# Projection phase of the Mamba block: shared results alternate between two PSUM pairs, scalar, vector and DMA queues are reordered, and the scan phase's start is released by narrower waits

A Trainium2 kernel in raw Bass, reviewed for correctness before it was run.

## The reference

~~~python
import numpy as np
import jax
import jax.numpy as jnp
def _softmax(x, axis=-1):
    return jax.nn.softmax(x, axis=axis)
def _gelu(x):
    return jax.nn.gelu(x, approximate=True)
def _silu(x):
    return jax.nn.silu(x)
def _sigmoid(x):
    return jax.nn.sigmoid(x)
def _layernorm(x, axis=-1, eps=1e-05):
    m = jnp.mean(x, axis=axis, keepdims=True)
    v = jnp.var(x, axis=axis, keepdims=True)
    return (x - m) / jnp.sqrt(v + eps)
def _scatter_add(tgt, idx, src, axis=0):
    return tgt.at[idx].add(src)
def _segment_sum(src, seg, n):
    return jax.ops.segment_sum(src, seg, n)
kernel_name = 'mk_adaln_d1_jaxref_r8_ff7227'
def setup_inputs(seed: int=0):
    np.random.seed(seed)
    _w = jnp.asarray
    def _L0_attn_setup():
        import jax, jax.numpy as jnp
        import numpy as np
        B_, L_, DM, DIN, DXB, DS, DC, DTR = (2, 512, 256, 512, 128, 16, 4, 128)
        key = jax.random.key(seed)
        ks = jax.random.split(key, 12)
        s = lambda k, shape, sc=0.02: jax.random.normal(k, shape, jnp.float32) * sc
        dt = jnp.exp(jax.random.uniform(ks[9], (DIN,), jnp.float32) * (np.log(0.1) - np.log(0.001)) + np.log(0.001))
        bdt = dt + jnp.log(-jnp.expm1(-dt))
        A_log = jnp.log(jnp.tile(jnp.arange(1, DS + 1, dtype=jnp.float32), (DIN, 1)))
        return {'hidden_states': jax.random.normal(ks[0], (B_, L_, DM), jnp.float32), 'Wx': s(ks[1], (DXB, DM)), 'bx': jnp.zeros((DXB,), jnp.float32), 'Wz': s(ks[2], (DIN, DM)), 'bz': jnp.zeros((DIN,), jnp.float32), 'conv_w': s(ks[3], (DIN, 1, DC), 0.2), 'conv_b': jnp.zeros((DIN,), jnp.float32), 'WB': s(ks[4], (DXB, DM)), 'WC': s(ks[5], (DIN, DM)), 'Wdt_down': s(ks[6], (DTR, DM)), 'Wdt': s(ks[7], (DIN, DTR), DTR ** (-0.5)), 'bdt': bdt, 'A_log': A_log, 'D': jnp.ones((DIN,), jnp.float32), 'Wout': s(ks[8], (DM, DIN)), 'bout': jnp.zeros((DM,), jnp.float32)}
    _L0_attn_in = _L0_attn_setup()
    def _L0_ffn_setup():
        import jax, jax.numpy as jnp
        import numpy as np
        NUM_EXPERTS = 8
        TOP_K = 2
        EMB = 256
        MLP = 512
        B, S = (4, 128)
        key = jax.random.key(seed)
        ks = jax.random.split(key, 5)
        scale_x = 1.0
        return {'x': jax.random.normal(ks[0], (B, S, EMB), dtype=jnp.float32), 'gate_kernel': jax.random.normal(ks[1], (EMB, NUM_EXPERTS), dtype=jnp.float32) / np.sqrt(EMB), 'w0_kernel': jax.random.normal(ks[2], (NUM_EXPERTS, EMB, MLP), dtype=jnp.float32) / np.sqrt(EMB), 'w1_kernel': jax.random.normal(ks[3], (NUM_EXPERTS, EMB, MLP), dtype=jnp.float32) / np.sqrt(EMB), 'wo_kernel': jax.random.normal(ks[4], (NUM_EXPERTS, MLP, EMB), dtype=jnp.float32) / np.sqrt(MLP)}
    _L0_ffn_in = _L0_ffn_setup()
    _L0_c = _w((lambda *s: np.random.randn(*s).astype(np.float32) * 0.05)(2, 256))
    _L0_wmod = _w((lambda *s: np.random.randn(*s).astype(np.float32) * 0.05)(256, 6 * 256) * 256 ** (-0.5))
    _d = {'L0_attn_hidden_states': _L0_attn_in['hidden_states'], 'L0_attn_Wx': _L0_attn_in['Wx'], 'L0_attn_bx': _L0_attn_in['bx'], 'L0_attn_Wz': _L0_attn_in['Wz'], 'L0_attn_bz': _L0_attn_in['bz'], 'L0_attn_conv_w': _L0_attn_in['conv_w'], 'L0_attn_conv_b': _L0_attn_in['conv_b'], 'L0_attn_WB': _L0_attn_in['WB'], 'L0_attn_WC': _L0_attn_in['WC'], 'L0_attn_Wdt_down': _L0_attn_in['Wdt_down'], 'L0_attn_Wdt': _L0_attn_in['Wdt'], 'L0_attn_bdt': _L0_attn_in['bdt'], 'L0_attn_A_log': _L0_attn_in['A_log'], 'L0_attn_D': _L0_attn_in['D'], 'L0_attn_Wout': _L0_attn_in['Wout'], 'L0_attn_bout': _L0_attn_in['bout'], 'L0_ffn_gate_kernel': _L0_ffn_in['gate_kernel'], 'L0_ffn_w0_kernel': _L0_ffn_in['w0_kernel'], 'L0_ffn_w1_kernel': _L0_ffn_in['w1_kernel'], 'L0_ffn_wo_kernel': _L0_ffn_in['wo_kernel'], 'L0_c': _L0_c, 'L0_wmod': _L0_wmod}
    _x0 = _d['L0_attn_hidden_states']
    _d['L0_attn_hidden_states'] = jax.random.normal(jax.random.fold_in(jax.random.key(seed), 1), (2, 1024, 256), dtype=_x0.dtype)
    del _x0
    return _d
def reference(L0_attn_hidden_states, L0_attn_Wx, L0_attn_bx, L0_attn_Wz, L0_attn_bz, L0_attn_conv_w, L0_attn_conv_b, L0_attn_WB, L0_attn_WC, L0_attn_Wdt_down, L0_attn_Wdt, L0_attn_bdt, L0_attn_A_log, L0_attn_D, L0_attn_Wout, L0_attn_bout, L0_ffn_gate_kernel, L0_ffn_w0_kernel, L0_ffn_w1_kernel, L0_ffn_wo_kernel, L0_c, L0_wmod):
    def _L0_attn_ref(hidden_states, Wx, bx, Wz, bz, conv_w, conv_b, WB, WC, Wdt_down, Wdt, bdt, A_log, D, Wout, bout):
        import jax, jax.numpy as jnp
        import numpy as np
        B_, L_, DM, DIN, DXB, DS, DC, DTR = (2, 512, 256, 512, 128, 16, 4, 128)
        b, l, dm = hidden_states.shape
        din, ds = A_log.shape
        dxb = Wx.shape[0]
        nBh = dxb // ds
        nCh = din // ds
        ng = nCh // nBh
        ch = din // nCh
        x = hidden_states @ Wx.T + bx
        z = hidden_states @ Wz.T + bz
        A = -jnp.exp(A_log)
        Bm = (hidden_states @ WB.T).reshape(b, l, nBh, ds)
        Bm = jnp.repeat(Bm, ng, axis=2)
        Cm = (hidden_states @ WC.T).reshape(b, l, nCh, ds)
        dt_lin = hidden_states @ Wdt_down.T @ Wdt.T + bdt
        delta = jax.nn.softplus(dt_lin + bdt)
        x = jnp.repeat(x.reshape(b, l, nBh, ds), ng, axis=2).reshape(b, l, din)
        xc = x.transpose(0, 2, 1)
        xc = jax.lax.conv_general_dilated(xc, conv_w, (1,), [(DC - 1, 0)], dimension_numbers=('NCH', 'OIH', 'NCH'), feature_group_count=din)
        u = jax.nn.silu(xc + conv_b[None, :, None]).transpose(0, 2, 1)
        u_t = u.transpose(1, 0, 2)
        d_t = delta.transpose(1, 0, 2)
        B_t = Bm.transpose(1, 0, 2, 3)
        C_t = Cm.transpose(1, 0, 2, 3)
        def step(h, inp):
            ut, dt_, bt, ct = inp
            dA = jnp.exp(dt_[..., None] * A)
            dBu = ((dt_ * ut).reshape(b, nCh, ch, 1) * bt[:, :, None, :]).reshape(b, din, ds)
            h = dA * h + dBu
            y = (h.reshape(b, nCh, ch, ds) * ct[:, :, None, :]).sum(-1).reshape(b, din)
            return (h, y)
        h0 = jnp.zeros((b, din, ds), hidden_states.dtype)
        _, ys = jax.lax.scan(step, h0, (u_t, d_t, B_t, C_t))
        y = ys.transpose(1, 0, 2)
        y = (y + u * D) * jax.nn.silu(z)
        return y @ Wout.T + bout
    def _L0_ffn_ref(x, gate_kernel, w0_kernel, w1_kernel, wo_kernel):
        import jax, jax.numpy as jnp
        import numpy as np
        NUM_EXPERTS = 8
        TOP_K = 2
        EMB = 256
        MLP = 512
        B, S = (4, 128)
        gate_logits = jnp.einsum('bsd,de->bse', x, gate_kernel)
        top_k_weights, top_k_indices = jax.lax.top_k(gate_logits, TOP_K)
        top_k_weights = jax.nn.softmax(top_k_weights.astype(jnp.float32), axis=-1).astype(x.dtype)
        one_hot = jax.nn.one_hot(top_k_indices, NUM_EXPERTS, dtype=x.dtype)
        combine = jnp.einsum('bsk,bske->bse', top_k_weights, one_hot)
        h0 = jnp.einsum('bsd,edm->bsem', x, w0_kernel)
        h1 = jnp.einsum('bsd,edm->bsem', x, w1_kernel)
        inter = jax.nn.silu(h0) * h1
        out = jnp.einsum('bse,bsem,emd->bsd', combine, inter, wo_kernel)
        return out
    x = L0_attn_hidden_states
    mod = (_silu(L0_c) @ L0_wmod).reshape(L0_c.shape[0], 6, 1, -1)
    sa, ca, ga, sb, cb, gb = (mod[:, 0], mod[:, 1], mod[:, 2], mod[:, 3], mod[:, 4], mod[:, 5])
    ga = (2 * (ga >= 0) - 1) * jnp.maximum(jnp.abs(ga), 0.25)
    gb = (2 * (gb >= 0) - 1) * jnp.maximum(jnp.abs(gb), 0.25)
    h = _layernorm(x, axis=-1) * (1 + ca) + sa
    x = x + ga * _L0_attn_ref(h, L0_attn_Wx, L0_attn_bx, L0_attn_Wz, L0_attn_bz, L0_attn_conv_w, L0_attn_conv_b, L0_attn_WB, L0_attn_WC, L0_attn_Wdt_down, L0_attn_Wdt, L0_attn_bdt, L0_attn_A_log, L0_attn_D, L0_attn_Wout, L0_attn_bout)
    h = _layernorm(x, axis=-1) * (1 + cb) + sb
    x = x + gb * _L0_ffn_ref(h, L0_ffn_gate_kernel, L0_ffn_w0_kernel, L0_ffn_w1_kernel, L0_ffn_wo_kernel)
    return x
_drawn_inputs = setup_inputs
def setup_inputs(seed=0):
    import zlib
    import numpy as np
    out = dict(_drawn_inputs(seed))
    spreads = {'L0_attn_bx': (0.0, 0.8),
     'L0_attn_bz': (0.0, 0.8),
     'L0_attn_conv_b': (0.0, 0.8),
     'L0_attn_D': (1.0, 0.6),
     'L0_attn_bout': (0.0, 2.0)}
    factors = {'L0_attn_Wx': 8.0,
     'L0_attn_Wz': 8.0,
     'L0_attn_conv_w': 8.0,
     'L0_attn_WB': 8.0,
     'L0_attn_WC': 8.0,
     'L0_attn_Wdt_down': 8.0,
     'L0_attn_Wdt': 8.0,
     'L0_attn_bdt': 8.0,
     'L0_attn_A_log': 8.0,
     'L0_attn_Wout': 8.0,
     'L0_ffn_gate_kernel': 8.0,
     'L0_ffn_w0_kernel': 8.0,
     'L0_ffn_w1_kernel': 8.0,
     'L0_ffn_wo_kernel': 8.0}
    for name, (base, spread) in spreads.items():
        noise = np.random.default_rng([zlib.crc32(name.encode()), seed]).standard_normal(out[name].shape)
        drawn = base * np.exp(spread * noise) if base else spread * noise
        out[name] = jnp.asarray(drawn.astype(out[name].dtype))
    for name, factor in factors.items():
        out[name] = (out[name] * factor).astype(out[name].dtype)
    return out
~~~

## The kernel before

This version passed the check below.

Parts that the change does not touch are left out, as marked.

~~~python
from contextlib import ExitStack
import numpy as np
import concourse.bass as bass
from concourse import mybir
F32 = mybir.dt.float32
BF16 = mybir.dt.bfloat16
U32 = mybir.dt.uint32
I32 = mybir.dt.int32
ALU = mybir.AluOpType
ACT = mybir.ActivationFunctionType
AX = mybir.AxisListType
P = 128
NB = 2
L = 1024
DM = 256
DIN = 512
DXB = 128
DS = 16
DC = 4
NE = 8
MLP = 512
T = NB * L
NT = T // P
NTB = L // P
KD = DM // P
CH = DIN // P
HF = 512
BLK = P // DS
GRP = 64
NBK = GRP // BLK
NG = NB * DIN // GRP
PARTS = 3
KM = MLP // P
LAG = 3
NS = (2 * T - NE) // P + NE
EPS = 1e-5
BX, CB, BDT, DD, BZ, CW, AL = 0, CH, 2 * CH, 3 * CH, 4 * CH, 5 * CH, 5 * CH + CH * DC
NCOL = AL + DIN // BLK
CI8, CIS, CYW, CTRI = P, P + NE, P + NE + NS, P + NE + NS + 2 * P - BLK
SPAIRS = (NS - 3) // 2
ZS = 3
assert NS % 2 and NS % ZS == 0
def adaln_mamba_moe(nc, x, cols, rows, consts, sels, cT, wmod, wx, wz, wB, wC, wdd, wdt, wout, gate, w0, w1, wo, out):
    ctx = ExitStack()
    with ctx:
        def sb(name, shape, dt=F32):
            return ctx.enter_context(nc.sbuf_tensor(name, shape, dt))
        def sem(name):
            return ctx.enter_context(nc.semaphore(name))
        xs_dram = nc.dram_tensor("expert_in_scratch", (NS * P, DM), F32, kind="Internal").ap()
        ys_dram = nc.dram_tensor("expert_out_scratch", (NS * P, DM), F32, kind="Internal").ap()
        parts_dram = nc.dram_tensor("parts_scratch", (2, NB * DIN // 32, PARTS, 32, L), BF16, kind="Internal").ap()
        C_dram = nc.dram_tensor("C_scratch", (NB * DIN, L), F32, kind="Internal").ap()
        sz_dram = nc.dram_tensor("silu_z_scratch", (NB * DIN, L), F32, kind="Internal").ap()
        B_dram = nc.dram_tensor("B_scratch", (NB * DXB, L), F32, kind="Internal").ap()
        PS = ctx.enter_context(nc.psum_tensor("PS", [P, 8, HF], F32))
        x_tok = sb("x_tok", [P, NT, DM])
        hT = sb("hT", [P, KD, T])
        uT = sb("uT", [P, NB * CH, L])
        col = sb("col", [P, NCOL])
        bdt2 = sb("bdt2", [P, CH])
        negA = sb("negA", [P, NB, DIN // BLK])
# ... lines 63 to 84 left out
        Y = sb("Y", [P, NB * CH * L])
        POOL = 20 * 1024
        pool = sb("pool", [P, POOL])
        def carve(area, size):
            at = [0]
            def take(n, dt=F32):
                words = n if dt is not BF16 else n // 2
                a = area[:, at[0]:at[0] + words]
                at[0] += words
                assert at[0] <= size, at[0]
                return a if dt is F32 else a.bitcast(dt)
            return take
        take = carve(Y, NB * CH * L)
        xn = take(2 * 4 * DM).rearrange("p (r t n) -> p r t n", r=2, t=4)
# ... lines 99 to 169 left out
        xn_done, turned, h_done = sem("xn_done"), sem("turned"), sem("h_done")
        six_mm, six_copied, x_mm, dt_mm = (sem(n) for n in ("six_mm", "six_copied", "x_mm", "dt_mm"))
        xpad_done, u_done, conv_step = sem("xpad_done"), sem("u_done"), sem("conv_step")
        sp_abs, sp_exp, sp_w, sp_ln, sp_k, sp_sub, sp_min = (
            sem(n) for n in ("sp_abs", "sp_exp", "sp_w", "sp_ln", "sp_k", "sp_sub", "sp_min"))
        dt_free, delta_done, du_done = sem("dt_free"), sem("delta_done"), sem("du_done")
        hi_done, r1_done, mid_done, lo_done = (sem(n) for n in ("hi_done", "r1_done", "mid_done", "lo_done"))
        parts_out = [sem(f"parts_out{r}") for r in range(4)]
        B_out, zC_out = sem("B_out"), [sem("zC_out0"), sem("zC_out1")]
        sz_in = sem("sz_in")
        a_over, b_over, c_over, passed = sem("a_over"), sem("b_over"), sem("c_over"), sem("passed")
        sel_done, stk_free = sem("sel_done"), sem("stk_free")
        stk_in, brep_in = [sem("stk_in0"), sem("stk_in1")], [sem("brep_in0"), sem("brep_in1")]
        crep_in = [sem(f"crep_in{h}") for h in range(4)]
        dl_mm, du_mm, exp_done, dbu_done = sem("dl_mm"), sem("du_mm"), sem("exp_done"), sem("dbu_done")
        scan_done, prod_done, ysum_done, yev_done = sem("scan_done"), sem("prod_done"), sem("ysum_done"), sem("yev_done")
        d_done, zero_rows, xs_zeroed, grow_done = (sem(n) for n in ("d_done", "zero_rows", "xs_zeroed", "grow_done"))
        v_done, o_mm, x2_step, aggr2_done, rstd2_done = (
            sem(n) for n in ("v_done", "o_mm", "x2_step", "aggr2_done", "rstd2_done"))
        m_step, kept, h2_mm, h2_done, g_mm = (sem(n) for n in ("m_step", "kept", "h2_mm", "h2_done", "g_mm"))
        route_step, count_mm, ex_done, max_done, index_done = (
            sem(n) for n in ("route_step", "count_mm", "ex_done", "max_done", "index_done"))
        w01_in, wo_in, sent, xg_in = sem("w01_in"), sem("wo_in"), sem("sent"), [sem("xg_in0"), sem("xg_in1")]
        xT_mm, xT_done, h0_mm, h01_mm, sil_done, inter_done = (sem(n) for n in ("xT_mm", "xT_done", "h0_mm", "h01_mm", "sil_done", "inter_done"))
        iT_mm, iT_done, oe_mm, yo_done = (sem(n) for n in ("iT_mm", "iT_done", "oe_mm", "yo_done"))
        yo_out = [sem("yo_out0"), sem("yo_out1")]
        placed, weighed, fin_done, out_done = sem("placed"), sem("weighed"), sem("fin_done"), sem("out_done")
        got = [sem(f"got{q}") for q in range(NT // 2)]
        ITEMS = 2 * CH
        SIX = 2 + 2 * CH
        SIX_DT, SIX_B, SIX_C, SIX_Z = 0, 3, (4, 5, 6, 7), (1, 2, 8, 9)
        def pair(bank):
            return PS[:, bank:bank + 2, :].rearrange("p a n -> p (a n)")
        ROUTE = dict(gap=5, picked=8)
        x_dram = x.rearrange("(t p) n -> p t n", p=P)
        out_dram = out.rearrange("(t p) n -> p t n", p=P)
        block = ctx.enter_context(nc.Block())
        @block.sync
        def _(sp):
            sp.dma_start(cT_sb, cT.rearrange("(k p) n -> p k n", p=P)).then_inc(small_in, 16)
            sp.dma_start(ident[:, :], consts[:, 0:P]).then_inc(small_in, 16)
            sp.dma_start(iota8[:, :], consts[:, CI8:CI8 + NE]).then_inc(small_in, 16)
            sp.dma_start(iota_s[:, :], consts[:, CIS:CIS + NS]).then_inc(small_in, 16)
            sp.dma_start(ywide[:, :], consts[:, CYW:CYW + 2 * P - BLK]).then_inc(small_in, 16)
            sp.dma_start(tri_f[:, :], consts[:, CTRI:CTRI + P]).then_inc(small_in, 16)
            sp.dma_start(col[:, :], cols).then_inc(small_in, 16)
            sp.dma_start(wmod_sb, wmod.rearrange("(k p) n -> p k n", p=P)).then_inc(wmod_in, 16)
            for i in range(NB):
                of = slice(NTB * i, NTB * i + NTB)
                sp.dma_start(x_tok[:, of, :], x_dram[:, of, :]).then_inc(x_in, 16)
            for dst, src in ((wdd_sb, wdd), (wx_sb, wx), (wB_sb, wB), (wC_sb, wC), (wz_sb[:, :, :], wz),
                             (wout_sb[:, :, :], wout), (gate_sb[:, :, :], gate)):
                sp.dma_start(dst, src.rearrange("(k p) n -> p k n", p=P)).then_inc(w_in, 16)
            sp.dma_start(wdt_sb, wdt).then_inc(w_in, 16)
            sp.dma_start(row[:, :], rows).then_inc(w_in, 16)
            sp.dma_start(sels_f[0:96, :, :], sels.rearrange("p (s n) -> p s n", s=4)).then_inc(sels_in, 16)
            sp.wait_ge(zero_rows, 1)
            for i in range(NS // ZS):
                sp.dma_start(xs_dram[ZS * P * i:ZS * P * i + ZS * P, :].rearrange("(n p) c -> p n c", p=P),
                             zrow[:, :].rearrange("p (n c) -> p n c", c=DM)).then_inc(xs_zeroed, 16)
            for r in range(4):
                sp.sem_inc(parts_out[r], 64)
            for r in range(2):
                sp.sem_inc(zC_out[r], 16)
            sp.sem_inc(B_out, 16)
            with sp.Fori(0, NB) as b:
                def staged_out(dst, c, use, r):
                    sp.wait_ge(six_copied, b * SIX + (use + 2))
                    sp.dma_start(dst[bass.ds(b * DIN + c * P, P), :], zC_st[:, r, :]).then_inc(zC_out[r], 16)
                def parts_of(i):
                    c, kind = i // 2, i % 2
                    sp.wait_ge(lo_done, b * ITEMS + (i + 1 + 2))
                    for q in range(4):
                        sp.dma_start(parts_dram[kind, bass.ds(b * (4 * CH) + c * 4 + q, 1)].rearrange("o a c n -> c (o a) n"),
                                     parts[32 * q:32 * q + 32, i % 4]).then_inc(parts_out[i % 4], 16)
                staged_out(sz_dram, 0, SIX_Z[0], 0)
                staged_out(sz_dram, 1, SIX_Z[1], 1)
                sp.wait_ge(six_copied, b * SIX + SIX_B + 2)
                sp.dma_start(B_dram[bass.ds(b * DXB, P), :], B_st).then_inc(B_out, 16)
                parts_of(0)
                staged_out(C_dram, 0, SIX_C[0], 0)
                parts_of(1)
                staged_out(C_dram, 1, SIX_C[1], 1)
                parts_of(2)
                staged_out(C_dram, 2, SIX_C[2], 0)
                parts_of(3)
                staged_out(C_dram, 3, SIX_C[3], 1)
                staged_out(sz_dram, 2, SIX_Z[2], 0)
                staged_out(sz_dram, 3, SIX_Z[3], 1)
                for i in range(4, ITEMS):
                    parts_of(i)
            for landed, n in [(B_out, NB)] + [(o, NB * CH) for o in zC_out] + [(o, NB * ITEMS) for o in parts_out]:
                first = 4 if landed in parts_out else 1
                sp.wait_ge(landed, 16 * (first + n))
            sp.wait_ge(a_over, 4)
            sp.sem_inc(stk_free, 2)
            sp.sem_inc(ysum_done, 2 * NBK)
            with sp.Fori(0, NG // 2) as g2:
                for r in range(2):
                    g = g2 * 2 + r
                    sp.wait_ge(stk_free, g2 * 2 + (r + 1))
                    for kind in range(2):
                        for q in range(2):
                            sp.dma_start(stk[0:96, r, kind, q, :],
                                         parts_dram[kind, bass.ds(g * 2 + q, 1)].rearrange("o a c n -> (o a c) n")
                                         ).then_inc(stk_in[r], 16)
                    sp.wait_ge(ysum_done, g2 * (2 * NBK) + (r * NBK + NBK))
                    sp.dma_start(brep[:, r, :], B_dram[bass.ds(g * DS, DS), :].unsqueeze(1).broadcast_to([DS, BLK, L])
                                 ).then_inc(brep_in[r], 16)
                    for h in range(4):
                        sp.wait_ge(ysum_done, g2 * (2 * NBK) + (r * NBK + 2 * h + 2 + NBK))
                        sp.dma_start(crep[:, h, :],
                                     C_dram[bass.ds(g * GRP + h * DS, DS), :].unsqueeze(1).broadcast_to([DS, BLK, L])
                                     ).then_inc(crep_in[h], 16)
            sp.dma_start(szT, sz_dram.rearrange("(g p) n -> p g n", p=P)).then_inc(sz_in, 16)
            sp.wait_ge(b_over, 4)
            for dst, src in ((w0_sb, w0), (w1_sb, w1)):
                for e in range(NE):
                    sp.dma_start(dst[:, e], src[e].rearrange("(k p) n -> p k n", p=P)).then_inc(w01_in, 16)
            sp.wait_ge(c_over, 4)
            for e in range(NE):
                sp.dma_start(wo_sb[:, e], wo[e].rearrange("(k p) n -> p k n", p=P)).then_inc(wo_in, 16)
            sp.wait_ge(sent, 16 * 2 * NT)
            def rows_in(slot, r):
                sp.dma_start(xg[:, r, :], xs_dram[bass.ds(slot * P, P), :]).then_inc(xg_in[r], 16)
            rows_in(0, 0)
            rows_in(1, 1)
            with sp.Fori(0, SPAIRS) as s2:
                for r in range(2):
# ... lines 299 to 307 left out
        def _(pe):
# ... lines 309 to 312 left out
                for k in range(KD):
                    m = pe.matmul(PS[:, 0, NB * j:NB * j + NB], wmod_sb[:, k, P * j:P * j + P], sc[:, k, :],
                                  start=k == 0, stop=k == KD - 1)
            m.then_inc(mod_mm, 1)
            for b in range(NB):
                for i, which in enumerate((2, 5, 4, 3)):
                    for k in range(KD):
                        m = pe.matmul(PS[:, 1 + 2 * b + i // 2, DM * (i % 2):DM * (i % 2) + DM], sc_wide[:, k, b, :],
                                      wmod_sb[:, k, DM * which:DM * which + DM], start=k == 0, stop=k == KD - 1)
            m.then_inc(mod_mm, 1)
            pe.sem_inc(h_done, 2)
            with pe.Fori(0, NB) as b:
                for j in range(2):
                    pe.wait_ge(xn_done, b * 8 + (4 * j + 4))
                    pe.wait_ge(h_done, b * 4 + (2 * j + 2))
                    for k in range(KD):
                        for t in range(4):
                            m = pe.transpose(PS[:, 6 + k, P * t:P * t + P], xn[:, j, t, P * k:P * k + P], ident[:, :])
                    m.then_inc(turned, 1)
            pe.wait_ge(w_in, 16 * 9)
            pe.wait_ge(h_done, 2 + 2 * 4)
            pe.wait_ge(grow_done, 1)
            pe.sem_inc(six_copied, 1)
            pe.sem_inc(dt_free, 2)
            pe.sem_inc(xpad_done, 1)
            with pe.Fori(0, NB) as b:
                def project(bank, k_chunks, w, rhs, done):
                    for half in range(2):
                        for k in range(k_chunks):
                            m = pe.matmul(PS[:, bank + half, :], w(k), rhs(k, half), start=k == 0, stop=k == k_chunks - 1)
                    m.then_inc(done, 1)
                def h_cols(k, half):
                    return hT[:, k, bass.ds(b * L + half * HF, HF)]
                def six(use, w):
                    pe.wait_ge(six_copied, b * SIX + (use + 1))
                    project(6, KD, w, h_cols, six_mm)
                def x_of(c):
                    pe.wait_ge(xpad_done, b * CH + (c + 1))
                    project(0, KD, lambda k: wx_sb[:, k, P * c:P * c + P], h_cols, x_mm)
                def dt_of(c):
                    if c == 0:
                        pe.wait_ge(six_copied, b * SIX + SIX_DT + 2)
                    pe.wait_ge(dt_free, b * CH + (c + 1))
                    project(2 + 2 * (c % 2), 1, lambda k: wdt_sb[:, P * c:P * c + P],
                            lambda k, half: dtd[:, HF * half:HF * half + HF], dt_mm)
                def C_of(c):
                    six(SIX_C[c], lambda k: wC_sb[:, k, P * c:P * c + P])
                def z_of(c):
                    six(SIX_Z[c], lambda k: wz_sb[:, k, P * c:P * c + P])
                x_of(0)
                six(SIX_DT, lambda k: wdd_sb[:, k, :])
                dt_of(0)
                x_of(1)
                dt_of(1)
                x_of(2)
                x_of(3)
                z_of(0)
                z_of(1)
                dt_of(2)
                dt_of(3)
                six(SIX_B, lambda k: wB_sb[:, k, :])
                for c in range(CH):
                    C_of(c)
                z_of(2)
                z_of(3)
            pe.drain().then_inc(a_over, 1)
            pe.wait_ge(sel_done, 1)
            pe.wait_ge(a_over, 4)
            pe.sem_inc(scan_done, 2)
            pe.sem_inc(dbu_done, 2)
            pe.sem_inc(exp_done, 1)
            pe.sem_inc(yev_done, 1)
            def front(g2, r, k):
                q, j = k // 4, k % 4
                n = g2 * (2 * NBK) + (r * NBK + k + 1)
                if k == 0:
                    pe.wait_ge(stk_in[r], g2 * 64 + 64)
                pe.wait_ge(dbu_done, n)
                for half in range(2):
                    m = pe.matmul(PS[:, 2 + 2 * (k % 2) + half, :], sel[0:96, j, :],
                                  stk[0:96, r, 1, q, HF * half:HF * half + HF], start=True, stop=True)
                m.then_inc(du_mm, 1)
                pe.wait_ge(exp_done, n)
                for half in range(2):
                    m = pe.matmul(PS[:, half, :], sel[0:96, j, :],
                                  stk[0:96, r, 0, q, HF * half:HF * half + HF], start=True, stop=True)
                m.then_inc(dl_mm, 1)
                if k == NBK - 1:
                    pe.wait_ge(dl_mm, n)
                    pe.sem_inc(stk_free, 1)
# ... lines 403 to 413 left out
            with pe.Fori(0, NG // 2 - 1) as g2:
                for r in range(2):
                    for k in range(NBK):
                        if k + LAG < NBK:
                            front(g2, r, k + LAG)
                        else:
                            front(g2 + r, 1 - r, k + LAG - NBK)
                        back(g2, r, k)
# ... lines 422 to 460 left out
            def expert_of(s2, r):
                return pe.value_load(etab[0:1, bass.ds(s2 * 2 + r, 1)], min_val=0, max_val=NE - 1)
            def hidden(s2, r):
                e = expert_of(s2, r)
# ... lines 465 to 507 left out
            outward(SPAIRS, 1)
            turn_inter(SPAIRS + 1, 0)
            outward(SPAIRS + 1, 0)
        @block.scalar
        def _(act):
            act.wait_ge(small_in, 16 * 7)
            act.activation(sc, cT_sb, ACT.Silu).then_inc(silu_c, 1)
            for b in range(NB):
                act.activation(negA[:, b, :], col[:, AL:NCOL], ACT.Exp).then_inc(col_done, 1)
            act.wait_ge(sels_in, 16)
            act.activation(sel[0:96, :, :], sels_f[0:96, :, :], ACT.Copy).then_inc(sel_done, 1)
            act.wait_ge(mod_step, 3)
            with act.Fori(0, NB) as b:
                for j in range(2):
                    act.wait_ge(turned, b * 2 + (j + 1 + 2))
                    for k in range(KD):
                        act.activation(hT[:, k, bass.ds(b * L + j * HF, HF)], PS[:, 6 + k, :], ACT.Identity,
                                       bias=modc[:, k, bass.ds(b, 1)], scale=modc[:, KD + k, bass.ds(b, 1)]).then_inc(h_done, 1)
            act.wait_ge(zero_done, 2)
            with act.Fori(0, NB) as b:
                def copy_six(use, dst):
                    act.wait_ge(six_mm, b * SIX + (use + 1))
                    act.activation(dst, pair(6), ACT.Copy).then_inc(six_copied, 1)
                def padded(c):
                    act.wait_ge(x_mm, b * CH + (c + 1))
                    if c >= 2:
                        act.wait_ge(conv_step, b * (CH * DC) + (c - 1) * DC)
                    act.activation(xpad[:, c % 2, DC - 1:DC - 1 + L], pair(0), ACT.Identity,
                                   bias=col[:, BX + c:BX + c + 1]).then_inc(xpad_done, 1)
                def silu_u(c):
                    act.wait_ge(conv_step, b * (CH * DC) + (c + 1) * DC)
                    act.activation(uT[:, bass.ds(b * CH + c, 1), :], acc[:, c % 2:c % 2 + 1, :], ACT.Silu,
                                   bias=col[:, CB + c:CB + c + 1]).then_inc(u_done, 1)
                def exp_abs(c):
                    act.wait_ge(dt_mm, b * CH + (c + 1))
                    act.wait_ge(sp_min, b * CH + (c + 1))
                    act.activation(spa[:, c % 2, :], pair(2 + 2 * (c % 2)), ACT.Abs, bias=bdt2[:, c:c + 1]).then_inc(sp_abs, 1)
                    act.wait_ge(sp_abs, b * CH + (c + 1))
                    act.activation(spa[:, c % 2, :], spa[:, c % 2, :], ACT.Exp, scale=-1.0).then_inc(sp_exp, 1)
                def ln_w(c):
                    act.wait_ge(sp_w, b * CH + (c + 1))
                    act.activation(spl[:, c % 2, :], spw[:, c % 2, :], ACT.Ln).then_inc(sp_ln, 1)
                def staged(n):
                    act.wait_ge(zC_out[n % 2], b * 64 + 16 * (n // 2 + 1))
                    return zC_st[:, n % 2, :]
                def copy_C(c):
                    copy_six(SIX_C[c], staged(2 + c))
                def silu_z(c):
                    to = staged(c if c < 2 else c + CH)
                    act.wait_ge(six_mm, b * SIX + (SIX_Z[c] + 1))
                    act.activation(to, pair(6), ACT.Silu, bias=col[:, BZ + c:BZ + c + 1]).then_inc(six_copied, 1)
                def hi(i):
                    c = i // 2
                    act.wait_ge(parts_out[i % 4], b * 128 + 64 * (i // 4 + 1))
                    if i % 2 == 0:
                        act.wait_ge(delta_done, b * CH + (c + 1))
                        src = delta[:, c % 2, :]
                    else:
                        act.wait_ge(du_done, b * CH + (c + 1))
                        src = spw[:, c % 2, :]
                    act.activation(parts[:, i % 4, 0, :], src, ACT.Copy).then_inc(hi_done, 1)
                def mid(i):
                    act.wait_ge(r1_done, b * ITEMS + (i + 1 + 3))
                    act.activation(parts[:, i % 4, 1, :], r1[:, i % 2, :], ACT.Copy).then_inc(mid_done, 1)
                padded(0)
                copy_six(SIX_DT, dtd)
                exp_abs(0)
                padded(1)
                exp_abs(1)
                ln_w(0)
                ln_w(1)
                padded(2)
                padded(3)
                silu_u(0)
                silu_u(1)
                silu_z(0)
                silu_z(1)
                exp_abs(2)
                exp_abs(3)
                hi(0)
                act.wait_ge(B_out, b * 16 + 16)
                copy_six(SIX_B, B_st)
                hi(1)
                mid(0)
                hi(2)
                mid(1)
                copy_C(0)
                hi(3)
                mid(2)
                copy_C(1)
                mid(3)
                ln_w(2)
                ln_w(3)
                copy_C(2)
                copy_C(3)
                silu_u(2)
                silu_u(3)
                silu_z(2)
                silu_z(3)
                hi(4)
                hi(5)
                mid(4)
                hi(6)
                mid(5)
                hi(7)
                mid(6)
                mid(7)
            act.drain().then_inc(a_over, 1)
            act.wait_ge(a_over, 4)
            act.sem_inc(prod_done, 2)
            decay = negA[:, :, :].rearrange("p b n -> p (b n)")
            with act.Fori(0, NG // 2) as g2:
                for n in range(2 * NBK):
                    act.wait_ge(dl_mm, g2 * (2 * NBK) + (n + 1))
                    act.wait_ge(scan_done, g2 * (2 * NBK) + (n + 1))
                    act.activation(da[:, n % 2, :], pair(0), ACT.Exp,
                                   scale=decay[:, bass.ds(g2 * (2 * NBK) + n, 1)]).then_inc(exp_done, 1)
            act.drain().then_inc(b_over, 1)
            act.wait_ge(b_over, 4)
            act.sem_inc(g_mm, 2)
            with act.Fori(0, NT // 2) as t:
                for j in range(2):
                    act.wait_ge(h2_mm, t * 2 + (j + 3))
                    act.wait_ge(g_mm, t * 2 + (j + 1))
                    act.activation(h2s[:, j], PS[:, 2 + j, 0:DM].rearrange("p (k n) -> p k n", k=KD), ACT.Copy).then_inc(h2_done, 1)
            act.wait_ge(route_step, ROUTE["gap"])
            act.activation(w12[:, 1, :], w12[:, 0, :], ACT.Exp).then_inc(ex_done, 1)
            act.drain().then_inc(c_over, 1)
            def take_rows(s2, r):
                act.wait_ge(xT_mm, s2 * 2 + (r + 1))
                act.wait_ge(h01_mm, s2 * 2 + (r + 1))
                act.activation(xgT[:, r], PS[:, 0, 0:DM].rearrange("p (k n) -> p k n", k=KD),
                               ACT.Copy).then_inc(xT_done, 1)
            def silu_h(s2, r):
                act.wait_ge(h0_mm, s2 * 2 + (r + 1))
                act.wait_ge(inter_done, s2 * 2 + (r + 1))
                act.activation(sil[:, r, :], PS[:, 2 + 2 * r, :], ACT.Silu).then_inc(sil_done, 1)
            def leave(s2, r):
                act.wait_ge(oe_mm, s2 * 2 + (r + 3))
                act.wait_ge(yo_out[r], s2 * 16 + 16)
                act.activation(yo[:, r, :], PS[:, 6 + r, 0:DM], ACT.Copy).then_inc(yo_done, 1)
                act.wait_ge(yo_done, s2 * 2 + (r + 3))
                act.dma_start(ys_dram[bass.ds(s2 * (2 * P) + r * P, P), :], yo[:, r, :]).then_inc(yo_out[r], 16)
# ... lines 651 to 668 left out
            for t in range(NT):
                act.wait_ge(got[t // 2], 16 * 4)
                act.activation(back_rows[:, 1, t, :], back_rows[:, 1, t, :], ACT.Copy, scale=w12[:, 3, t:t + 1]).then_inc(weighed, 1)
        @block.vector
        def _(dve):
# ... lines 674 to 679 left out
            for b in range(NB):
                dve.tensor_copy(Dcol[:, CH * b:CH * b + CH], col[:, DD:DD + CH]).then_inc(d_done, 1)
            dve.memset(xpad[:, :, 0:DC - 1], 0.0).then_inc(zero_done, 1)
            dve.tensor_scalar(bdt2[:, :], col[:, BDT:BDT + CH], 2.0, None, ALU.mult).then_inc(zero_done, 1)
            dve.wait_ge(col_done, NB)
            dve.tensor_scalar(negA[:, :, :], negA[:, :, :], -1.0, None, ALU.mult).then_inc(col_done, 1)
# ... lines 686 to 722 left out
            with dve.Fori(0, NB) as b:
                def conv(c):
                    dve.wait_ge(xpad_done, b * CH + (c + 2))
                    dve.wait_ge(u_done, b * CH + (c + 1))
                    for k in range(DC):
                        tap = col[:, CW + DC * c + k:CW + DC * c + k + 1]
                        if k == 0:
                            dve.tensor_scalar(acc[:, c % 2, :], xpad[:, c % 2, k:k + L], tap, None, ALU.mult).then_inc(conv_step, 1)
                        else:
                            dve.wait_ge(conv_step, b * (CH * DC) + (c * DC + k))
                            dve.scalar_tensor_tensor(acc[:, c % 2, :], xpad[:, c % 2, k:k + L], tap, acc[:, c % 2, :],
                                                     ALU.mult, ALU.add).then_inc(conv_step, 1)
                def one_plus(c):
                    dve.wait_ge(sp_exp, b * CH + (c + 1))
                    dve.wait_ge(r1_done, b * ITEMS + (2 * c + 1))
                    dve.tensor_scalar(spw[:, c % 2, :], spa[:, c % 2, :], 1.0, None, ALU.add).then_inc(sp_w, 1)
                    dve.tensor_scalar(delta[:, c % 2, :], pair(2 + 2 * (c % 2)), bdt2[:, c:c + 1], 0.0, ALU.add, ALU.max).then_inc(dt_free, 1)
                def rounding(c):
                    dve.wait_ge(sp_ln, b * CH + (c + 1))
                    dve.scalar_tensor_tensor(spw[:, c % 2, :], spw[:, c % 2, :], -1.0, spa[:, c % 2, :],
                                             ALU.add, ALU.subtract).then_inc(sp_k, 1)
                def delta_of(c):
                    dve.wait_ge(sp_sub, b * CH + (c + 1))
                    dve.tensor_tensor(spl[:, c % 2, :], spl[:, c % 2, :], spa[:, c % 2, :], ALU.min).then_inc(sp_min, 1)
                    dve.wait_ge(sp_min, b * CH + (c + 3))
                    dve.wait_ge(dt_free, b * CH + (c + 3))
                    dve.tensor_tensor(delta[:, c % 2, :], spl[:, c % 2, :], delta[:, c % 2, :], ALU.add).then_inc(delta_done, 1)
                def rest(i):
                    src = delta if i % 2 == 0 else spw
                    dve.wait_ge(hi_done, b * ITEMS + (i + 1))
                    dve.wait_ge(lo_done, b * ITEMS + (i + 1))
                    dve.tensor_tensor(r1[:, i % 2, :], src[:, i // 2 % 2, :], parts[:, i % 4, 0, :],
                                      ALU.subtract).then_inc(r1_done, 1)
                conv(0)
                one_plus(0)
                conv(1)
                one_plus(1)
                rounding(0)
                rounding(1)
                delta_of(0)
                delta_of(1)
                conv(2)
                rest(0)
                rest(1)
                conv(3)
                one_plus(2)
                rest(2)
                rest(3)
                one_plus(3)
                rounding(2)
                rounding(3)
                delta_of(2)
                delta_of(3)
                for i in range(4, 8):
                    rest(i)
            dve.drain().then_inc(a_over, 1)
            dve.wait_ge(a_over, 4)
            def drive(g2, r, k):
                n = r * NBK + k
                if k == 0:
                    dve.wait_ge(brep_in[r], g2 * 16 + 16)
                dve.wait_ge(du_mm, g2 * (2 * NBK) + (n + 1))
                dve.wait_ge(scan_done, g2 * (2 * NBK) + (n + 1))
                dve.tensor_tensor(dbu[:, k % 2, :], pair(2 + 2 * (k % 2)), brep[:, r, :], ALU.mult).then_inc(dbu_done, 1)
            def scan(g2, r, k):
                n = r * NBK + k
                dve.wait_ge(exp_done, g2 * (2 * NBK) + (n + 2))
                dve.wait_ge(dbu_done, g2 * (2 * NBK) + (n + 3))
                dve.wait_ge(prod_done, g2 * (2 * NBK) + (n + 1))
                dve.tensor_tensor_scan(hst[:, k % 2, :], da[:, k % 2, :], dbu[:, k % 2, :], 0.0,
                                       ALU.mult, ALU.add).then_inc(scan_done, 1)
            def leave(g2):
                dve.wait_ge(ysum_done, g2 * (2 * NBK) + 4 * NBK)
                chunk = uT[:, bass.ds(g2, 1), :].rearrange("p c n -> p (c n)")
                dve.scalar_tensor_tensor(chunk, chunk, Dcol[:, bass.ds(g2, 1)], pair(6), ALU.mult, ALU.add).then_inc(yev_done, 1)
            def chunk_of_blocks(g2, first):
                for r in range(2):
                    drive(g2, r, 0)
                    for k in range(1, NBK):
                        drive(g2, r, k)
                        scan(g2, r, k - 1)
                        if r == 0 and k == LAG and not first:
                            leave(g2 - 1)
                    scan(g2, r, NBK - 1)
# ... lines 807 to 816 left out
            with dve.Fori(0, NB) as b:
                def gated(t, j):
                    def tokens(a):
                        return a[:, bass.ds(b, 1), :, bass.ds(t * (2 * P) + j * P, P)].rearrange("p b c n -> p (b c) n")
                    dve.wait_ge(o_mm, b * NTB + t * 2 + (j + 1))
                    dve.tensor_tensor(v_st[:, j], tokens(y4), tokens(sz4), ALU.mult).then_inc(v_done, 1)
# ... lines 823 to 963 left out
        def _(gp):
# ... lines 965 to 970 left out
            with gp.Fori(0, NB) as b:
# ... lines 972 to 979 left out
                def low(i):
                    gp.wait_ge(mid_done, b * ITEMS + (i + 1))
                    gp.tensor_tensor(parts[:, i % 4, 2, :], r1[:, i % 2, :], parts[:, i % 4, 1, :], ALU.subtract).then_inc(lo_done, 1)
                for c in range(0, CH, 2):
# ... lines 984 to 987 left out
                    for i in range(4):
                        low(2 * c + i)
            gp.drain().then_inc(a_over, 1)
            gp.wait_ge(a_over, 4)
            with gp.Fori(0, NG) as g:
                for k in range(NBK):
# ... lines 994 to 1024 left out
def kernel(**inputs):
# ... lines 1026 to 1031 left out
    def by_channel(v):
        v = v.reshape(CH, P, -1)
        return v.transpose(1, 0, 2).reshape(P, -1)
    def repeated(v):
        v = v.reshape(DXB // DS, 1, DS, -1)
        return _np.broadcast_to(v, (DXB // DS, DIN // DXB, DS, v.shape[-1])).reshape(DIN, -1)
    cols = _np.concatenate([by_channel(repeated(at["bx"])), by_channel(at["conv_b"]), by_channel(at["bdt"]),
                            by_channel(at["D"]), by_channel(at["bz"]), by_channel(at["conv_w"].reshape(DIN, DC)),
# ... lines 1040 to 1060 left out
    for name, v in arrays.items():
        v = _np.ascontiguousarray(v)
        feeds[f"in_{name}"] = v
        args.append(nc.dram_tensor(f"in_{name}", v.shape, _mybir.dt.from_np(v.dtype), kind="ExternalInput").ap())
    args.append(nc.dram_tensor("out", (T, DM), _mybir.dt.float32, kind="ExternalOutput").ap())
    adaln_mamba_moe(nc, *args)
    r = _run(nc, [feeds], core_ids=[0])
    return r.results[0]["out"].reshape(NB, L, DM)
~~~

## The change

The ten shared projections per batch used to go through one PSUM pair, so the tensor engine waited for every evacuation. Once the x projections are finished, their pair at bank 0 becomes a second slot, and uses alternate between the two pairs. The ACT, DVE and SP streams are reordered so the three-part splits start earlier between the projections. At the end, the first stacked load and the tensor engine's first scan matmuls wait only for what they need instead of the full phase barrier.

~~~diff
--- before.py
+++ after.py
@@ -197,8 +197,10 @@
         got = [sem(f"got{q}") for q in range(NT // 2)]
         ITEMS = 2 * CH
         SIX = 2 + 2 * CH
         SIX_DT, SIX_B, SIX_C, SIX_Z = 0, 3, (4, 5, 6, 7), (1, 2, 8, 9)
+        def six_bank(use):
+            return 6 if use == 0 or use % 2 else 0
         def pair(bank):
             return PS[:, bank:bank + 2, :].rearrange("p a n -> p (a n)")
         ROUTE = dict(gap=5, picked=8)
         x_dram = x.rearrange("(t p) n -> p t n", p=P)
@@ -233,36 +235,38 @@
                 sp.sem_inc(zC_out[r], 16)
             sp.sem_inc(B_out, 16)
             with sp.Fori(0, NB) as b:
                 def staged_out(dst, c, use, r):
-                    sp.wait_ge(six_copied, b * SIX + (use + 2))
+                    sp.wait_ge(six_copied, b * SIX + (use + 3))
                     sp.dma_start(dst[bass.ds(b * DIN + c * P, P), :], zC_st[:, r, :]).then_inc(zC_out[r], 16)
                 def parts_of(i):
                     c, kind = i // 2, i % 2
                     sp.wait_ge(lo_done, b * ITEMS + (i + 1 + 2))
                     for q in range(4):
                         sp.dma_start(parts_dram[kind, bass.ds(b * (4 * CH) + c * 4 + q, 1)].rearrange("o a c n -> c (o a) n"),
                                      parts[32 * q:32 * q + 32, i % 4]).then_inc(parts_out[i % 4], 16)
                 staged_out(sz_dram, 0, SIX_Z[0], 0)
+                parts_of(0)
                 staged_out(sz_dram, 1, SIX_Z[1], 1)
-                sp.wait_ge(six_copied, b * SIX + SIX_B + 2)
+                parts_of(1)
+                parts_of(2)
+                sp.wait_ge(six_copied, b * SIX + SIX_B + 3)
                 sp.dma_start(B_dram[bass.ds(b * DXB, P), :], B_st).then_inc(B_out, 16)
-                parts_of(0)
+                parts_of(3)
                 staged_out(C_dram, 0, SIX_C[0], 0)
-                parts_of(1)
                 staged_out(C_dram, 1, SIX_C[1], 1)
-                parts_of(2)
                 staged_out(C_dram, 2, SIX_C[2], 0)
-                parts_of(3)
                 staged_out(C_dram, 3, SIX_C[3], 1)
                 staged_out(sz_dram, 2, SIX_Z[2], 0)
+                parts_of(4)
                 staged_out(sz_dram, 3, SIX_Z[3], 1)
-                for i in range(4, ITEMS):
-                    parts_of(i)
-            for landed, n in [(B_out, NB)] + [(o, NB * CH) for o in zC_out] + [(o, NB * ITEMS) for o in parts_out]:
-                first = 4 if landed in parts_out else 1
-                sp.wait_ge(landed, 16 * (first + n))
-            sp.wait_ge(a_over, 4)
+                parts_of(5)
+                parts_of(6)
+                parts_of(7)
+            sp.wait_ge(six_mm, NB * SIX)
+            sp.wait_ge(dt_mm, NB * CH)
+            for r in range(4):
+                sp.wait_ge(parts_out[r], 64 * (1 + ITEMS // 4))
             sp.sem_inc(stk_free, 2)
             sp.sem_inc(ysum_done, 2 * NBK)
             with sp.Fori(0, NG // 2) as g2:
                 for r in range(2):
@@ -272,8 +276,13 @@
                         for q in range(2):
                             sp.dma_start(stk[0:96, r, kind, q, :],
                                          parts_dram[kind, bass.ds(g * 2 + q, 1)].rearrange("o a c n -> (o a c) n")
                                          ).then_inc(stk_in[r], 16)
+                    if r == 0:
+                        for landed, n in [(B_out, NB)] + [(o, NB * CH) for o in zC_out] + [(o, NB * ITEMS) for o in parts_out]:
+                            first = 4 if landed in parts_out else 1
+                            sp.wait_ge(landed, 16 * (first + n))
+                        sp.wait_ge(a_over, 4)
                     sp.wait_ge(ysum_done, g2 * (2 * NBK) + (r * NBK + NBK))
                     sp.dma_start(brep[:, r, :], B_dram[bass.ds(g * DS, DS), :].unsqueeze(1).broadcast_to([DS, BLK, L])
                                  ).then_inc(brep_in[r], 16)
                     for h in range(4):
@@ -331,9 +340,9 @@
                     m.then_inc(turned, 1)
             pe.wait_ge(w_in, 16 * 9)
             pe.wait_ge(h_done, 2 + 2 * 4)
             pe.wait_ge(grow_done, 1)
-            pe.sem_inc(six_copied, 1)
+            pe.sem_inc(six_copied, 2)
             pe.sem_inc(dt_free, 2)
             pe.sem_inc(xpad_done, 1)
             with pe.Fori(0, NB) as b:
                 def project(bank, k_chunks, w, rhs, done):
@@ -343,16 +352,21 @@
                     m.then_inc(done, 1)
                 def h_cols(k, half):
                     return hT[:, k, bass.ds(b * L + half * HF, HF)]
                 def six(use, w):
-                    pe.wait_ge(six_copied, b * SIX + (use + 1))
-                    project(6, KD, w, h_cols, six_mm)
+                    if use == 2:
+                        pe.wait_ge(xpad_done, b * CH + (CH + 1))
+                    else:
+                        pe.wait_ge(six_copied, b * SIX + (use + 2 if use < 2 else use + 1))
+                    project(six_bank(use), KD, w, h_cols, six_mm)
                 def x_of(c):
+                    if c == 0:
+                        pe.wait_ge(six_copied, b * SIX + 1)
                     pe.wait_ge(xpad_done, b * CH + (c + 1))
                     project(0, KD, lambda k: wx_sb[:, k, P * c:P * c + P], h_cols, x_mm)
                 def dt_of(c):
                     if c == 0:
-                        pe.wait_ge(six_copied, b * SIX + SIX_DT + 2)
+                        pe.wait_ge(six_copied, b * SIX + SIX_DT + 3)
                     pe.wait_ge(dt_free, b * CH + (c + 1))
                     project(2 + 2 * (c % 2), 1, lambda k: wdt_sb[:, P * c:P * c + P],
                             lambda k, half: dtd[:, HF * half:HF * half + HF], dt_mm)
                 def C_of(c):
@@ -366,19 +380,21 @@
                 dt_of(1)
                 x_of(2)
                 x_of(3)
                 z_of(0)
+                dt_of(2)
                 z_of(1)
-                dt_of(2)
                 dt_of(3)
                 six(SIX_B, lambda k: wB_sb[:, k, :])
                 for c in range(CH):
                     C_of(c)
                 z_of(2)
                 z_of(3)
             pe.drain().then_inc(a_over, 1)
             pe.wait_ge(sel_done, 1)
-            pe.wait_ge(a_over, 4)
+            pe.wait_ge(xpad_done, 1 + NB * CH)
+            pe.wait_ge(dt_free, 2 + NB * CH)
+            pe.wait_ge(six_copied, 2 + NB * SIX)
             pe.sem_inc(scan_done, 2)
             pe.sem_inc(dbu_done, 2)
             pe.sem_inc(exp_done, 1)
             pe.sem_inc(yev_done, 1)
@@ -526,9 +542,9 @@
             act.wait_ge(zero_done, 2)
             with act.Fori(0, NB) as b:
                 def copy_six(use, dst):
                     act.wait_ge(six_mm, b * SIX + (use + 1))
-                    act.activation(dst, pair(6), ACT.Copy).then_inc(six_copied, 1)
+                    act.activation(dst, pair(six_bank(use)), ACT.Copy).then_inc(six_copied, 1)
                 def padded(c):
                     act.wait_ge(x_mm, b * CH + (c + 1))
                     if c >= 2:
                         act.wait_ge(conv_step, b * (CH * DC) + (c - 1) * DC)
@@ -554,9 +570,9 @@
                     copy_six(SIX_C[c], staged(2 + c))
                 def silu_z(c):
                     to = staged(c if c < 2 else c + CH)
                     act.wait_ge(six_mm, b * SIX + (SIX_Z[c] + 1))
-                    act.activation(to, pair(6), ACT.Silu, bias=col[:, BZ + c:BZ + c + 1]).then_inc(six_copied, 1)
+                    act.activation(to, pair(six_bank(SIX_Z[c])), ACT.Silu, bias=col[:, BZ + c:BZ + c + 1]).then_inc(six_copied, 1)
                 def hi(i):
                     c = i // 2
                     act.wait_ge(parts_out[i % 4], b * 128 + 64 * (i // 4 + 1))
                     if i % 2 == 0:
@@ -573,41 +589,41 @@
                 copy_six(SIX_DT, dtd)
                 exp_abs(0)
                 padded(1)
                 exp_abs(1)
+                padded(2)
                 ln_w(0)
                 ln_w(1)
-                padded(2)
                 padded(3)
                 silu_u(0)
                 silu_u(1)
+                hi(0)
+                hi(1)
                 silu_z(0)
+                mid(0)
                 silu_z(1)
+                hi(2)
+                mid(1)
                 exp_abs(2)
                 exp_abs(3)
-                hi(0)
+                hi(3)
+                mid(2)
                 act.wait_ge(B_out, b * 16 + 16)
                 copy_six(SIX_B, B_st)
-                hi(1)
-                mid(0)
-                hi(2)
-                mid(1)
+                mid(3)
                 copy_C(0)
-                hi(3)
-                mid(2)
                 copy_C(1)
-                mid(3)
                 ln_w(2)
                 ln_w(3)
                 copy_C(2)
                 copy_C(3)
                 silu_u(2)
                 silu_u(3)
-                silu_z(2)
-                silu_z(3)
                 hi(4)
                 hi(5)
+                silu_z(2)
                 mid(4)
+                silu_z(3)
                 hi(6)
                 mid(5)
                 hi(7)
                 mid(6)
@@ -760,14 +776,14 @@
                 rounding(0)
                 rounding(1)
                 delta_of(0)
                 delta_of(1)
+                rest(0)
                 conv(2)
-                rest(0)
                 rest(1)
                 conv(3)
+                rest(2)
                 one_plus(2)
-                rest(2)
                 rest(3)
                 one_plus(3)
                 rounding(2)
                 rounding(3)
~~~

## The check

The check is the build for the chip, then a run in the instruction-level simulator with its race detector on. The run must end, and the outputs must be finite and agree with the reference within bounds. The ways it can end:

A. it passes
B. a data race: two accesses to the same memory (SBUF, PSUM or DRAM) that nothing orders, a PSUM bank conflict among them
C. a semaphore race: a wait that different increments can meet, or an increment or clear that is not ordered with a wait and can change what the wait sees
D. deadlock or hang: instructions wait on each other for ever, whether the build finds the cycle, the simulator stops, or the run times out
E. NaN or inf turns up in an output or on the way
F. wrong values: finite, but they differ from the reference by more than the check allows
G. a read of memory that was never written or still holds another tile's data, or an access out of bounds
H. the build refuses the kernel: no space, an operand or instruction that the hardware rules do not allow, or a check of the builder such as low-precision accumulation
I. the chip stops the program with an error

## The review, before the run

**PSUM pairs 0 and 6.** `six_bank` gives uses 0, 1, 3, 5, 7, 9 to pair 6 and uses 2, 4, 6, 8 to pair 0. `pe.sem_inc(six_copied, 2)` means use u of trip b is evacuated at `10b+u+3`.
- Use 0 waits `10b+2`, which is use 9 of the previous trip. Use 1 waits `10b+3`, which is use 0. Both cover pair 6.
- Use 2 takes pair 0 from the x projections and waits `xpad_done >= 4b+5`. With the preset of 1, that is `padded(3)` of this trip.
- Use u >= 3 waits `10b+u+1`, which is use u-2, the last user of the same pair.
- `x_of(0)` waits `10b+1`, which is use 8 of the previous trip, the last user of pair 0.
- ACT still evacuates uses in order 0 to 9, and both `copy_six` and `silu_z` read `six_bank`.

**Shifted waits.** `staged_out` (`use + 3`), `SIX_B + 3` and `SIX_DT + 3` all follow the new preset. PE's preset precedes any ACT increment, because ACT needs `six_mm` first.

**Deadlock, stage by stage.**
- `padded(2)`, now before `ln_w(0)`, needs `conv(0)`, which needs `padded(0)`, and PE's `x_of(2)`, which needs `padded(1)`.
- PE's `dt_of(2)`, now before `z_of(1)`, needs `one_plus(0)`, hence `exp_abs(0)`, which is earlier on ACT.
- `hi(0)` and `hi(1)` need `delta_done` and `du_done`, which rest on `ln_w` and `silu_u`, already issued.
- DVE's `rest(0)` before `conv(2)` needs `hi(0)`, which needs `conv(1)` and `delta_of(0)`, both ahead of `rest(0)` on DVE.
- `rest(2)` needs `hi(2)` and `low(0)`, so `mid(0)`. `rest(3)` needs `hi(3)` and `low(1)`, so `mid(1)`. ACT issues all of these before `mid(2)` and `mid(3)` respectively.
- SP's `parts_of(3)` before C0 needs `mid(3)`, which ACT runs before `copy_C(0)`. `copy_C(2)` waits for C0's store, which then can issue.
- In trip 1, `hi(0)` needs `parts_out[0] >= 192`, reached by items 0 and 4 of trip 0.

No cycle was found.

**Reuse of scratch.** `one_plus(2)` overwrites `spw` and `delta` slot 0 after `rest(1)` (`r1_done >= 8b+5`, preset 3). `one_plus(3)` follows `rest(3)`. `zC_st` slots stay in order z0, C0, C2, z2 and z1, C1, C3, z3. `parts` slots are held by `parts_out`.

**PE enters the scan early.** The waits are `xpad_done` 9, `dt_free` 10 and `six_copied` 22, all final totals. Banks 0–1 and 6–7 are then evacuated. Banks 2–5 are released by `one_plus(3)`, which itself follows `exp_abs(3)` through `sp_exp`. That ordering matters because the Trainium skill's PSUM page says access by two engines to one bank and quadrant at once is an error, not a stall. ACT and DVE still wait `a_over >= 4`, and PE's increment comes before its own early work, so the barrier closes.

**SP's early `stk` load.** Each `parts_out[r] >= 192` is exactly the preset plus trip 0's two items of 64, and trip 1's increments cannot precede it. Group 0 reads `parts_dram` indices 0 and 1, both batch 0, while stores still in flight write 16 and up. `B_dram`, `C_dram` and the second `stk` half come only after the full landed list and `a_over`, placed at `r == 0`.

**Least trust.** The first `stk` half, 8 KiB per partition if `r` is the outer free axis, is written before `a_over`. Its place in `pool` is in lines not shown. If it overlays `wdd`, `wx`, `wB`, `wC`, `wdt` or `dtd`, then `six_mm >= 20` and `dt_mm >= 8` retire every PE read. If it overlaid `parts`, it would race. The carved weights total 3072 words against 2048 needed, and the two chosen waits match exactly those operands, so the safe layout is the likelier one.

**Numerics and shapes** are unchanged: same operands, same matmul grouping, same activations.

Chances: A 0.70, B 0.15, C 0.03, D 0.05, E 0.01, F 0.03, G 0.01, H 0.01, I 0.01.

Forecast: A

## The result

The version passed the check.

## Which parts matter

Each of these was run through the same check:

- the change without its part at lines 246 to 335 (from `staged_out(sz_dram, 1, SIX_Z[1], 1)`) of the kernel before: deadlocked ("DeadlockException: Deadlock detected! / simulate(): machine quiescent with 23 timeline(s) still parked — deadlock: /   core 0 I-1914: parked on SemWait { wait: SyncWait { sync_type: semaphore, id: 118, ant_name: Some("six_mm"), wait_mode: sem_ge_reg, wait_value: None, wait_reg: Some("Activation_tmp_1911") }, receive_overhead_ns: 8 }")
- the change without its part at lines 347 to 354 (from `pe.wait_ge(six_copied, b * SIX + (use + 1))`) of the kernel before: read memory that it had not written, or went out of bounds ("RuntimeError: Attempt to read data for sbuf tensor pool (id: 35) accessed memory that's uninitialized")
- the change without its part at lines 370 to 530 (from `z_of(1)`) of the kernel before: failed with a data race ("PsumBankConflict: PSUM bank conflict (core 0): PE WRITE(PS) and the earlier Activation READ(PS) both use PSUM bank 6, partitions 0-31, and nothing orders them: the earlier instruction is Activation instruction #41 and engine PE is only synchronized with Activation instructions through #39. Two engines may not access one 2048-byte PSUM bank within the same 32-partition quadrant at the same time, reads included and whether or not their bytes overlap (here partitions 0-127 on Activation and 0-127 on PE): the bank is one single-ported RAM per partition and t")

## Why

The change rests on one count, shared by PE, ACT and SP, and one mapping, shared by PE and ACT. Three runs, each with one part put back, show what happens when they disagree.

**The preset of `six_copied`.** `pe.sem_inc(six_copied, 2)` makes the evacuation of use u in trip b visible at `10b + u + 3`. The waits for a given evacuation moved with it: `use + 3` in `staged_out`, `SIX_B + 3`, `SIX_DT + 3`, and `use + 2` in `six` for uses 0 and 1. From use 3 on, `six` keeps `use + 1`, which under the new preset means use u-2 instead of use u-1.

The first run restored the part that contains the preset of 1, and deadlocked. PE does `x_of(0)` and then comes to `six(SIX_DT, ...)`, where it needs `six_copied >= 2` and finds 1. The next increment belongs to ACT's `copy_six(SIX_DT, dtd)`, which stands behind its own wait for `six_mm`, and that comes from the matmuls after PE's wait. The tool found ACT parked on `six_mm`. That run also restored the old SP order and the later start of SP, so it does not test those separately.

**`dtd` before `dt_of(0)`.** The second run restored PE's old waits, and its fixed pair 6 in `six`, under the preset of 2. `SIX_DT + 2` is then 2 on trip 0, which the preset alone meets, so the `dtd` matmul may run before ACT has written `dtd`. The reported uninitialised read in `pool` fits this. The carving of `dtd` is left out, so that link is inferred.

**Writer and reader on the same pair.** PE writes `six_bank(use)`, and ACT must read the same pair. The third run put `pair(6)` back into `copy_six`, and a bank 6 conflict followed.

The numbers in the message can be counted out:
- ACT issues 4 activations at the start and 8 for `hT`, so `padded(0)` of trip 0 is #13.
- `copy_six(SIX_B, B_st)` is then #39, `mid(3)` is #40 and `copy_C(0)` is #41.
- PE's use 5 waits `six_copied >= 6`, which is two presets and four evacuations, the last of them #39.

With `pair(6)`, #41 reads bank 6 while PE is allowed to write it. In the passing version #41 reads pair 0. The use u-2 wait therefore relies on PE and ACT alternating the pairs alike.

**Handing over pair 0.** Use 2 takes it from the x projections under `xpad_done >= 4b + 5`, which is `padded(3)`. `x_of(0)` of trip 1 takes it back under `six_copied >= 11`, which is use 8 of trip 0. A value one lower in either place would release the pair before its last read (not run).

**PE's early entry to the scan.** The waits 9, 10 and 22 are the final totals of `xpad_done`, `dt_free` and `six_copied`. Together they cover pairs 0, 2, 4 and 6. ACT's reads of pairs 2 and 4 are covered through `one_plus`, which waits for `sp_exp`. The third run went back to the stricter `a_over` wait, so only the full pass supports these narrower ones.

**SP's early `stk` load.** `parts_out[r] >= 192` is the preset of 64 and two items of 64. Trip 1 cannot fill in for a missing part, because `hi(r)` of trip 1 itself waits for 192 before that slot is written again. The load reads indices 0 and 1, while trip 1's stores begin at 16. Its landing place in SBUF depends on lines left out. The full pass, with the race detector on, is the evidence that `six_mm` and `dt_mm` suffice there.

**Queue order.** The moved `hi`, `mid`, `rest` and `parts_of` calls form no cycle, as the pass shows. Neither the ACT order after `copy_six` nor the DVE order was put back on its own, so their individual weight is not settled.

## On a chip

A pass in the simulator does not show that the second pair and the earlier scan start save time on a chip, and no timing was shown. The Trainium skill's ScalarE page says Exp, Ln and Silu come from fitted tables with per-function error bounds; nothing shown says whether the simulator evaluates those tables, so the margin on a chip is open.

## The review in hindsight

The forecast was right. The deciding step was the trace of `six_bank` against the preset: "use u of trip b is evacuated at `10b+u+3`", followed by the check that "ACT still evacuates uses in order 0 to 9, and both `copy_six` and `silu_z` read `six_bank`". The runs with parts left out broke at these points: the preset, the shifted `dtd` wait (inferred from the message), and the pair that `copy_six` reads.

The argument on `parts_out[r] >= 192` was also right: it states that trip 1's increments cannot come first, though it does not name the reason, the wait in `hi(r)`.

One gap is small but real. The deadlock list does not walk the new places of `parts_of(0)` to `parts_of(2)`, nor that of `parts_of(4)` between the stores of z2 and z3, nor `silu_z(2)` ahead of `mid(4)`. All close: ACT issues `mid(0)` before `silu_z(1)`, `mid(1)` and `mid(2)` before `copy_six(SIX_B, B_st)`, and `mid(4)` before `silu_z(3)`. `silu_z(2)` needs the store of C2, which SP places earlier, and PE's use 8, which waits for use 6. The safe layout of `stk` was argued from matching sizes, and openly marked as likely rather than shown.

## What to carry to other kernels

When a single buffer becomes two alternating ones, recompute the semaphore's preset and every wait on it together, in all engines. One preset too low deadlocked here, and a stale wait under the higher preset was, as far as the message shows, met before the data existed. Check that the producer and the consumer derive the buffer from the same function of the use number: here a consumer left on the old pair became a PSUM bank conflict, because the producer's wait then guarded the wrong read.
